# A change to a kernel

A Trainium2 kernel in raw Bass. Each change is traced through the code before it is run; then its result is given, and at the end why.

## The inputs

The reference program's inputs, by name, type and shape:

~~~text
L0_attn_x: float32 [2, 512, 512]
L0_attn_wq: float32 [512, 4096]
L0_attn_wk: float32 [512, 1024]
L0_attn_wv: float32 [512, 1024]
L0_attn_wo: float32 [4096, 512]
L0_ffn_router_w: float32 [512, 16]
L0_ffn_router_b: float32 [16]
L0_ffn_router_bias: float32 [16]
L0_ffn_ew1: float32 [16, 512, 128]
L0_ffn_eb1: float32 [16, 128]
L0_ffn_ew2: float32 [16, 512, 128]
L0_ffn_eb2: float32 [16, 128]
L0_ffn_ew3: float32 [16, 128, 512]
L0_ffn_eb3: float32 [16, 512]
L0_ffn_sw1: float32 [512, 256]
L0_ffn_sb1: float32 [256]
L0_ffn_sw2: float32 [512, 256]
L0_ffn_sb2: float32 [256]
L0_ffn_sw3: float32 [256, 512]
L0_ffn_sb3: float32 [512]
L0_c: float32 [2, 512]
L0_wmod: float32 [512, 3072]
L1_attn_wq: float32 [512, 512]
L1_attn_wk: float32 [512, 512]
L1_attn_wv: float32 [512, 512]
L1_attn_wo: float32 [512, 512]
L1_ffn_W: float32 [512, 512]
L1_ffn_b: float32 [512]
L1_ffn_Wq: float32 [256, 512]
L1_ffn_Wk: float32 [256, 512]
L1_ffn_A: float32 [8, 16, 512]
L1_ffn_Bm: float32 [8, 512, 16]
L1_c: float32 [2, 512]
L1_wmod: float32 [512, 3072]
~~~

## The kernel

This version passes the check below. Parts that the changes do not touch are left out, as marked.

~~~python
from contextlib import ExitStack
import numpy as np
import concourse.bass as bass
from concourse import mybir
F32 = mybir.dt.float32
F32R = mybir.dt.float32r
BF16 = mybir.dt.bfloat16
ALU = mybir.AluOpType
ACT = mybir.ActivationFunctionType
AX_X = mybir.AxisListType.X
P = 128
B, T, D = 2, 512, 512
KT = D // P
TT = T // P
# ... lines 15 to 17 left out
REP = H0 // KV0
PAIRS = KV0 // 2
E0, INTER, GROUPS = 16, 128, 4
EX = E0 + 2
# ... lines 22 to 24 left out
NEG = -1e30
# ... lines 26 to 57 left out
def three_passes(pe, out, left, right, k, start, stop):
    (lh, ll), (rh, rl) = left, right
    pe.matmul(out, lh, rh, start=start, stop=False)
    pe.matmul(out, lh, rl, start=False, stop=False)
    return pe.matmul(out, ll, rh, start=False, stop=stop)
# ... lines 63 to 66 left out
        self.eng, self.sem, self.n = eng, sem, 0
# ... lines 68 to 71 left out
class Modulation:
# ... lines 73 to 75 left out
        sb = lambda n, s: ctx.enter_context(nc.sbuf_tensor(f"{name}_{n}", s, F32))
# ... lines 77 to 128 left out
    def dve_columns(self, dve, pair):
# ... lines 130 to 136 left out
        link(dve.tensor_scalar(mod[:, m + 1, :], mod[:, m + 1, :], 1.0, None, ALU.add))
    def dve_gates(self, dve, gate):
        link, raw = self.link, self.row[0:B, 2:4, :]
        dve.wait_ge(self.row_out, 4)
        link(dve.tensor_scalar(gate[0:B, :, :], raw, 0.0, 2.0, ALU.is_ge, ALU.mult))
        link(dve.scalar_tensor_tensor(out=raw, in0=raw, scalar=-1.0, in1=raw, op0=ALU.mult, op1=ALU.max))
        link(dve.tensor_scalar(raw, raw, 0.25, None, ALU.max))
        link(dve.scalar_tensor_tensor(out=gate[0:B, :, :], in0=gate[0:B, :, :], scalar=-1.0, in1=raw,
                                      op0=ALU.add, op1=ALU.mult))
# ... lines 146 to 161 left out
class Norm:
    def __init__(self, nc, ctx, g, name, scale, shift, gate=None, x_dram=None, mod_ready=None, hf=None, xn=None):
        sb = lambda n, s, t=F32: ctx.enter_context(nc.sbuf_tensor(f"{name}_{n}", s, t))
        sem = lambda n: g.sem(f"{name}_{n}")
        self.g, self.scale, self.shift, self.gate = g, scale, shift, gate
# ... lines 167 to 183 left out
    def dve_stats(self, dve):
# ... lines 185 to 192 left out
        for b in range(B):
# ... lines 194 to 205 left out
            dve.tensor_scalar(self.var[:, h], self.mv[:, h, 1], EPS, None, ALU.add).then_inc(self.var_ready, 1)
# ... lines 207 to 210 left out
            link(dve.tensor_scalar(self.fix[:, h], self.fix[:, h], -0.5, 1.5, ALU.mult, ALU.add))
# ... lines 212 to 223 left out
    def act(self, act):
# ... lines 225 to 231 left out
        for b in range(B):
            for k in range(KT):
                act.wait_ge(self.turned, b * KT + k + 1)
                act.activation(self.hf[:, k, b * T:(b + 1) * T], g.bank[k][:, :], ACT.Identity,
                               scale=g.mod[:, self.scale, k * B + b:k * B + b + 1],
                               bias=g.mod[:, self.shift, k * B + b:k * B + b + 1]).then_inc(self.affine, 1)
# ... lines 238 to 251 left out
    def act_hi(self, act, n):
        b, k = divmod(n, KT)
# ... lines 254 to 256 left out
    def pool(self, pool):
        g = self.g
        if self.gate is not None:
            for t in range(NT):
# ... lines 261 to 263 left out
                pool.tensor_tensor(g.x[:, t, :], g.x[:, t, :], self.xn[:, t, :], ALU.add)\
# ... lines 265 to 270 left out
KINDS = ("S", "T", "PV", "O", "OUT", "PROJ", "V")
def attention_order(more):
# ... lines 273 to 281 left out
    for s in range(STEPS):
        extra = {}
        if s + 1 < STEPS or more:
            for x, at in zip((4, 0, 1, 2, 3), PROJ_AT):
                extra.setdefault(at, []).append(("PROJ", s + 1, x))
        if s == 0 or (s == STEPS - 1 and more):
            for t, at in enumerate(V_AT):
                extra.setdefault(at, []).append(("V", 1 if s == 0 else 0, t))
        for u in range(TT):
            before = (s, u - 1) if u else (s - 1, TT - 1)
            rest = tail(*before) if before[0] >= 0 else []
# ... lines 293 to 296 left out
            for h, (a, z) in enumerate(zip((0, *cuts), (*cuts, len(rest)))):
                if h < REP:
                    ops.append(("S", s, u, h))
# ... lines 300 to 312 left out
def layer0_attention(nc, g, chunks, wv_chunks, rope):
    with ExitStack() as ctx:
        g.sem = semaphores(nc, ctx)
        sb = lambda n, s, t=F32: ctx.enter_context(nc.sbuf_tensor(f"a0_{n}", s, t))
# ... lines 317 to 329 left out
        probs = sb("probs", [P, 2, REP, T])
# ... lines 331 to 333 left out
        ring = REP * 2
        negmax = sb("negmax", [P, ring])
        rowsum = sb("rowsum", [P, ring])
        rsum = sb("rsum", [P, ring])
        score_banks, turn_banks, out_bank, mm_banks = g.bank[0:3], g.bank[3:5], g.bank[5], g.bank[6:8]
        raw_in = [sem(f"raw_in{r}") for r in range(RAW)]
        table_in = sem("table_in")
        names = ("raw_hi", "split", "scores", "maxed", "exped", "rsummed", "normed", "turned_mm", "pt_hi_done",
                 "pt_done", "pv", "o_hi_done", "o_done", "out_mm", "zeroed", "proj_mm", "rotated", "roped",
                 "qk_hi_done", "qk_done", "v_mm", "v_hi_done")
        s_ = {n: sem(n) for n in names}
# ... lines 345 to 355 left out
        def weight_order(more):
            ops = attention_order(more)
            at = {op: n for n, op in enumerate(ops)}
            out = [(2 + 3 * h, ("O", h), 0) for h in range(REP)]
            for s in (0, 2):
                if s == 0 or more:
# ... lines 362 to 365 left out
            if more:
# ... lines 367 to 369 left out
        class Turn:
            def __init__(self, it, more=True, ahead=False):
                self.it, self.ahead, self.more = it, ahead, more
                self.ops = first_ops if ahead else attention_order(more)
                self.n = {}
                seen = {}
                m = -MM_AHEAD if ahead else 0
                for op in self.ops:
                    k = op[0]
                    self.n[op] = seen.get(k, 0)
                    seen[k] = self.n[op] + 1
                    if k == "PV" and op[2] == op[3]:
                        self.n["O", op[1], op[2]] = seen.get("O", 0)
                        seen["O"] = seen.get("O", 0) + 1
                    if k in MM:
                        self.n["MM", op] = m
                        m += 1
                self.weights = ([(0, w, 0) for w in W_AHEAD] if ahead else weight_order(more))
                for n, (_, w, kv) in enumerate(self.weights):
                    self.n["W", w, kv] = n - (len(W_AHEAD) if ahead else 0)
            def before(self, kind):
                if self.ahead:
                    return 0
                return self.it * PER[kind] + AHEAD.get(kind, 0)
            def done(self, *op):
                return self.before(op[0]) + (self.n[op] + 1)
            def bank(self, op):
                return self.n["MM", op] % 2
            def free(self, m):
                r = m % 2
                ahead = (MM_AHEAD + (1 if r else 0)) // 2
                n = m // 2 + 1 + ahead
                return freed[r], (n if self.ahead else self.it * (MM_PER // 2) + n)
            def evacuated(self, op):
                return self.free(self.n["MM", op])
            def chunk_in(self, c):
                r = c % RAW
                ahead = sum(x % RAW == r for x in range(-len(W_AHEAD), 0))
                n = c // RAW + 1 + ahead
                return raw_in[r], (n * 16 if self.ahead else self.it * (W_PER // RAW * 16) + n * 16)
            def split_count(self, c):
                n = c + 1 + len(W_AHEAD)
                return n if self.ahead else self.it * W_PER + n
# ... lines 413 to 443 left out
        def act_split(eng, tr, what, which, kv):
            c, hi, lo, src = chunk_views(tr, what, which, kv)
            if not tr.ahead:
                if what == "K":
                    eng.wait_ge(s_["proj_mm"], tr.done("PROJ", 2 * kv - 1, REP))
                elif what == "Q":
                    eng.wait_ge(s_["proj_mm"], tr.done("PROJ", 2 * kv - 1, which))
                elif what == "Vw":
                    eng.wait_ge(s_["v_mm"], tr.done("V", 1, TT - 1))
                elif kv == 0:
                    eng.wait_ge(s_["out_mm"], tr.before("OUT"))
                else:
                    eng.wait_ge(s_["out_mm"], tr.done("OUT", 1, TT - 1))
# ... lines 457 to 464 left out
        def pool_rope(eng, tr, op):
            eng.wait_ge(s_["rotated"], tr.done(*op))
            if not tr.ahead or tr.n[op] >= 2:
                eng.wait_ge(s_["qk_done"], tr.done(*op) - 2)
            eng.tensor_tensor(turned[:, rope_slot(tr, op), :], by_cos[:, :], by_sin[:, :], ALU.add)\
               .then_inc(s_["roped"], 1)
        def act_rope(eng, tr, op):
            _, s, x = op
            if not tr.ahead:
                eng.wait_ge(s_["scores"], tr.before("S") + (s - 1) * TT * REP)
            eng.wait_ge(s_["roped"], tr.done(*op))
            eng.activation(qk[0][:, s % 2, x, :], turned[:, rope_slot(tr, op), :], ACT.Copy)\
               .then_inc(s_["qk_hi_done"], 1)
        def pool_rope_lo(eng, tr, op):
            _, s, x = op
            eng.wait_ge(s_["qk_hi_done"], tr.done(*op))
# ... lines 481 to 483 left out
            items = [(at, 1, part, op) for at, part, op in pieces]
            items += [(n, 0, "split", w) for n, *w in tr.weights]
            return [x[2:] for x in sorted(items, key=lambda x: x[:2])]
        def pool_turn(eng, tr):
            work = [(n + lag, part, op) for n, op in enumerate(tr.ops) if op[0] == "PROJ"
                    for part, lag in (("rope", 2), ("lo", 5))]
            for part, op in with_weights(tr, work):
                if part == "split":
                    pool_split(eng, tr, *op[0], op[1])
                elif part == "rope":
                    pool_rope(eng, tr, op)
                else:
                    pool_rope_lo(eng, tr, op)
        def pe_turn(eng, tr):
            for op in tr.ops:
                kind = op[0]
                if kind in MM:
                    m = tr.n["MM", op]
                    bank = mm_banks[m % 2]
                    if not (tr.ahead and m < 2 - MM_AHEAD):
                        eng.wait_ge(*tr.free(m - 2))
                if kind == "PROJ":
                    _, s, x = op
                    b = s % B
                    w, key, kv = project_source(tr, op)
                    if tr.ahead:
                        eng.wait_ge(s_["split"], tr.split_count(tr.n["W", key, 0]))
                    elif s > 1:
                        eng.wait_ge(s_["split"], tr.split_count(tr.n["W", key, kv]))
                    cols = slice(b * T, (b + 1) * T)
                    for k in range(KT):
                        mm = three_passes(eng, bank[:, :], [t[:, k, :] for t in w],
                                          [t[:, k, cols] for t in (g.hh, g.hl)], k, k == 0, k == KT - 1)
                    mm.then_inc(s_["proj_mm"], 1)
                elif kind == "V":
                    _, b, t = op
                    if tr.ahead:
                        eng.wait_ge(s_["split"], tr.split_count(tr.n["W", ("Vw", 1), 0]))
                    elif b == 0:
                        eng.wait_ge(s_["split"], tr.split_count(tr.n["W", ("Vw", 1), 2]))
                    cols = slice(b * T + t * P, b * T + (t + 1) * P)
                    for k in range(KT):
                        mm = three_passes(eng, bank[:, 0:2 * HD0], [x[:, k, cols] for x in (g.hh, g.hl)],
                                          [x[:, k, :] for x in wv], k, k == 0, k == KT - 1)
                    mm.then_inc(s_["v_mm"], 1)
                elif kind == "OUT":
                    _, s, u = op
                    eng.wait_ge(s_["o_done"], tr.before("O") + tr.n["O", s, u] + 1)
                    eng.wait_ge(s_["split"], tr.split_count(tr.n["W", ("O", REP - 1), s // 2]))
                    slot = tr.n["O", s, u] % 2
                    for h in range(REP):
                        mm = three_passes(eng, bank[:, :], [t[:, slot, h * P:(h + 1) * P] for t in o],
                                          [t[:, h, :] for t in wo], h, h == 0, h == REP - 1)
                    mm.then_inc(s_["out_mm"], 1)
# ... lines 538 to 544 stand in the diff
                    elif u == 0:
                        eng.wait_ge(s_["qk_done"], tr.done("PROJ", s, h))
                    width = max(2 * P, (u + 1) * P)
# ... lines 548 to 556 stand in the diff
                    if j == 0:
                        eng.wait_ge(s_["normed"], tr.done("S", s, u, REP - 1))
                    eng.wait_ge(s_["pt_done"], tr.before("T") + max(n - 1, 0))
                    unit = s * TT + u
                    for h in range(REP):
                        mm = eng.transpose(turn_banks[n % 2][:, h * P:(h + 1) * P],
                                           probs[:, unit % 2, h, j * P:(j + 1) * P], g.ident[:, :])
                    mm.then_inc(s_["turned_mm"], 1)
                elif kind == "PV":
                    _, s, u, j = op
                    slot = tr.n["T", s, u, j] % 2
                    b, kv = s % B, s // 2
                    eng.wait_ge(s_["pt_done"], tr.done("T", s, u, j))
                    if j == 0:
                        if u == 0 and s == 0:
                            eng.wait_ge(*tr.free(-2))
                            eng.wait_ge(*tr.free(-1))
                        elif u == 0 and s == 1:
                            eng.wait_ge(*tr.evacuated(("V", 1, TT - 2)))
                            eng.wait_ge(*tr.evacuated(("V", 1, TT - 1)))
                        eng.wait_ge(s_["o_done"], tr.before("O") + tr.n["O", s, u])
                    three_passes(eng, out_bank[:, :], [t[:, b, j, kv * HD0:(kv + 1) * HD0] for t in v],
                                 [t[:, slot, :] for t in pt], 0, j == 0, j == u).then_inc(s_["pv"], 1)
        def act_turn(eng, tr):
            lags = {"S": [("exp", 0)], "T": [("hi", 0)], "PV": [("hi", 0)],
                    "PROJ": [("copy", 0), ("turned", 4)], "V": [("hi", 0)]}
            pieces = sorted((n + lag, m, part, op) for n, op in enumerate(tr.ops)
                            for m, (part, lag) in enumerate(lags.get(op[0], ())))
            for part, op in with_weights(tr, [(n, part, op) for n, _, part, op in pieces]):
                kind = op[0]
                if part == "split":
                    act_split(eng, tr, *op[0], op[1])
                elif part == "turned":
                    act_rope(eng, tr, op)
                elif kind == "PROJ":
                    n, slot = tr.n[op], rope_slot(tr, op)
                    eng.wait_ge(s_["proj_mm"], tr.done(*op))
                    if not (tr.ahead and n < 2):
                        eng.wait_ge(s_["rotated"], tr.done(*op) - 2)
                    eng.activation(plain[:, slot, :], mm_banks[tr.bank(op)][:, :], ACT.Copy,
                                   scale=float(HD0) ** -0.5 if op[2] < REP else 1.0)\
                       .then_inc(freed[tr.bank(op)], 1)
                elif kind == "V":
                    _, b, t = op
                    eng.wait_ge(s_["v_mm"], tr.done(*op))
                    if not tr.ahead:
                        eng.wait_ge(s_["pv"], tr.done("PV", 2, TT - 1, TT - 1) if b == 0 else tr.before("PV"))
                    eng.activation(v[0][:, b, t, :], mm_banks[tr.bank(op)][:, 0:2 * HD0], ACT.Copy)\
                       .then_inc(s_["v_hi_done"], 1)
                elif kind == "S":
                    _, s, u, h = op
# ... lines 608 to 621 stand in the diff
                    eng.wait_ge(s_["turned_mm"], tr.done(*op))
                    if n >= 2:
                        eng.wait_ge(s_["pv"], tr.before("PV") + (n - 1))
                    else:
                        eng.wait_ge(s_["pv"], tr.before("PV"))
                    eng.activation(pt[0][:, n % 2, :], turn_banks[n % 2][:, :], ACT.Copy)\
                       .then_inc(s_["pt_hi_done"], 1)
                elif kind == "PV" and op[2] == op[3]:
                    k = tr.n["O", op[1], op[2]]
                    eng.wait_ge(s_["pv"], tr.done(*op))
                    eng.wait_ge(s_["out_mm"], tr.before("OUT") + max(k - 1, 0))
                    eng.activation(o[0][:, k % 2, :], out_bank[:, :], ACT.Copy).then_inc(s_["o_hi_done"], 1)
        def dve_turn(eng, tr):
            lags = {"S": [("max", 1), ("norm", 3)], "T": [("lo", 1)], "PV": [("lo", 3)],
                    "PROJ": [("rotate", 3)],
                    "V": [("lo", 3)], "OUT": [("add", 4)]}
            for part, op in late(tr.ops, lags):
                kind = op[0]
                if kind == "PROJ":
                    n, slot = tr.n[op], rope_slot(tr, op)
                    eng.wait_ge(*tr.evacuated(op))
                    if not (tr.ahead and n == 0):
                        eng.wait_ge(s_["roped"], tr.done(*op) - 1)
                    half = HD0 // 2
                    eng.tensor_tensor(by_cos[:, :], plain[:, slot, :], table[:, 0, :], ALU.mult)
                    for a, z in ((0, half), (half, 0)):
                        last = eng.tensor_tensor(by_sin[z:z + half, :], plain[a:a + half, slot, :],
                                                 table[a:a + half, 1, :], ALU.mult)
                    last.then_inc(s_["rotated"], 1)
                elif kind == "V":
                    _, b, t = op
                    eng.wait_ge(s_["v_hi_done"], tr.done(*op))
                    eng.tensor_tensor(v[1][:, b, t, :], mm_banks[tr.bank(op)][:, 0:2 * HD0],
                                      v[0][:, b, t, :].bitcast(F32), ALU.subtract)\
# ... lines 656 to 665 stand in the diff
                    eng.wait_ge(s_["exped"], tr.done(*op))
                    eng.reciprocal(rsum[:, n % ring:n % ring + 1], rowsum[:, n % ring:n % ring + 1])\
                       .then_inc(s_["rsummed"], 1)
                    eng.wait_ge(s_["rsummed"], tr.done(*op))
                    p_ = probs[:, unit % 2, h, 0:(u + 1) * P]
                    eng.tensor_scalar(p_, p_, rsum[:, n % ring:n % ring + 1], None, ALU.mult)\
                       .then_inc(s_["normed"], 1)
                elif kind == "T":
                    n = tr.n[op]
                    eng.wait_ge(s_["pt_hi_done"], tr.done(*op))
                    eng.tensor_tensor(pt[1][:, n % 2, :], turn_banks[n % 2][:, :], pt[0][:, n % 2, :].bitcast(F32),
                                      ALU.subtract).then_inc(s_["pt_done"], 1)
                elif kind == "PV" and op[2] == op[3]:
                    k = tr.n["O", op[1], op[2]]
                    eng.wait_ge(s_["o_hi_done"], tr.before("O") + (k + 1))
                    eng.tensor_tensor(o[1][:, k % 2, :], out_bank[:, :], o[0][:, k % 2, :].bitcast(F32),
                                      ALU.subtract).then_inc(s_["o_done"], 1)
                elif kind == "OUT":
                    _, s, u = op
                    y = g.y[:, (s % B) * TT + u, :]
                    eng.wait_ge(s_["out_mm"], tr.done(*op))
                    eng.wait_ge(*(tr.evacuated(("OUT", s - 2, u)) if s >= 2 else tr.free(-1)))
                    eng.tensor_tensor(y, mm_banks[tr.bank(op)][:, :], y, ALU.add)\
# ... lines 689 to 698 stand in the diff
            sync.dma_start(table[:, :, :], rope).then_inc(table_in, 16)
            turns(sync, sync_turn)
        @block.gpsimd
        def _(pool):
            turns(pool, pool_turn)
        @block.tensor
        def _(pe):
            turns(pe, pe_turn)
        @block.scalar
        def _(act):
            turns(act, act_turn)
        @block.vector
        def _(dve):
            dve.memset(g.y[:, :, :], 0.0).then_inc(s_["zeroed"], 1)
            dve.wait_ge(s_["zeroed"], 1)
            dve.wait_ge(table_in, 16)
            turns(dve, dve_turn)
class Router:
    def __init__(self, nc, ctx, g, norm, bank, w, b, bias, descend):
        sb = lambda n, s: ctx.enter_context(nc.sbuf_tensor(f"r_{n}", s, F32))
        sem = lambda n: g.sem(f"r_{n}")
        self.g, self.norm, self.bank = g, norm, bank
        self.srcs = (w, b, bias, descend)
        self.w = sb("w", [P, KT, E0])
        self.b, self.bias, self.descend = (sb(n, [P, E0]) for n in ("b", "bias", "descend"))
        self.e, self.p, self.q, self.hit, self.kept = (sb(n, [P, NT, E0]) for n in ("e", "p", "q", "hit", "kept"))
        self.one, self.two = sb("one", [P, NT]), sb("two", [P, NT])
        self.gmax, self.keep, self.ghit, self.gq = (sb(n, [P, NT, GROUPS]) for n in ("gmax", "keep", "ghit", "gq"))
        self.loaded, self.logits, self.chain, self.shifted, self.exped = (
            sem(n) for n in ("loaded", "logits", "chain", "shifted", "exped"))
    def load(self, eng):
        for dst, src in zip((self.w[:, :, :], self.b[:, :], self.bias[:, :], self.descend[:, :]), self.srcs):
            eng.dma_start(dst, src).then_inc(self.loaded, 16)
    def pe(self, pe):
        pe.wait_ge(self.loaded, 64)
        for t in range(NT):
            if t % TT == 0:
                pe.wait_ge(self.norm.affine, (t // TT + 1) * KT)
            for k in range(KT):
                mm = pe.matmul(self.bank[:, t * E0:(t + 1) * E0], self.norm.hf[:, k, t * P:(t + 1) * P],
                               self.w[:, k, :], start=(k == 0), stop=(k == KT - 1))
        mm.then_inc(self.logits, 1)
    def act(self, act):
        act.wait_ge(self.shifted, 1)
        act.activation(self.e[:, :, :], self.e[:, :, :], ACT.Exp).then_inc(self.exped, 1)
    def dve(self, dve):
        g = self.g
        link = Chain(dve, self.chain)
        over = lambda x, n: x.unsqueeze(2).to_broadcast([P, NT, n])
        each = lambda x, n: x.unsqueeze(1).to_broadcast([P, NT, n])
        dve.wait_ge(self.logits, 1)
        dve.wait_ge(self.loaded, 64)
        link(dve.tensor_tensor(self.e[:, :, :], self.bank[:, 0:NT * E0].rearrange("p (t e) -> p t e", e=E0),
                               each(self.b[:, :], E0), ALU.add))
        link(dve.tensor_reduce(self.one[:, :], self.e[:, :, :], AX_X, ALU.max))
        dve.tensor_tensor(self.e[:, :, :], self.e[:, :, :], over(self.one[:, :], E0), ALU.subtract)\
           .then_inc(self.shifted, 1)
        dve.wait_ge(self.exped, 1)
        link(dve.tensor_reduce(self.one[:, :], self.e[:, :, :], AX_X, ALU.add))
        link(dve.reciprocal(self.two[:, :], self.one[:, :]))
        link(dve.tensor_tensor(self.p[:, :, :], self.e[:, :, :], over(self.two[:, :], E0), ALU.mult))
        link(dve.tensor_tensor(self.p[:, :, :], self.p[:, :, :], each(self.bias[:, :], E0), ALU.add))
        def best_two(values, work, hit, kept, n):
            for turn in range(2):
                src = values if turn == 0 else work
                link(dve.tensor_reduce(self.one[:, :], src, AX_X, ALU.max))
                link(dve.tensor_tensor(hit, src, over(self.one[:, :], n), ALU.is_equal))
                link(dve.tensor_tensor(hit, hit, each(self.descend[:, 0:n], n), ALU.mult))
                link(dve.tensor_reduce(self.two[:, :], hit, AX_X, ALU.max))
                link(dve.tensor_tensor(hit, hit, over(self.two[:, :], n), ALU.is_equal))
                if turn == 0:
                    link(dve.tensor_copy(kept, hit))
                    link(dve.scalar_tensor_tensor(out=work, in0=hit, scalar=NEG, in1=src,
                                                  op0=ALU.mult, op1=ALU.add))
                else:
                    link(dve.tensor_tensor(kept, kept, hit, ALU.add))
        link(dve.tensor_reduce(self.gmax[:, :, :].rearrange("p t a -> p (t a)"),
                               self.p[:, :, :].rearrange("p t (a e) -> p (t a) e", a=GROUPS), AX_X, ALU.max))
# ... lines 777 to 781 left out
        link(dve.tensor_scalar(self.keep[:, :, :], self.keep[:, :, :], -1.0, -NEG, ALU.add, ALU.mult))
        link(dve.tensor_tensor(by_group(self.q), by_group(self.q), wide, ALU.add))
# ... lines 784 to 786 left out
def layer0_experts(nc, g, chunks, biases, b3, next_c, next_wmod):
    with ExitStack() as ctx:
        g.sem = semaphores(nc, ctx)
        sb = lambda n, s, t=F32: ctx.enter_context(nc.sbuf_tensor(f"e0_{n}", s, t))
# ... lines 791 to 795 left out
        bias = sb("bias", [P, EX, 2])
# ... lines 797 to 806 left out
        s_ = {n: sem(n) for n in names}
# ... lines 808 to 847 left out
        def pool_turn(pool, it, more):
# ... lines 849 to 852 left out
            pool.tensor_copy(bias_now[:, :, :], bias[:, bass.ds(it * 2, 2), :]).then_inc(s_["bias_set"], 1)
            lo_expert(pool, 1, it * 2 + 1)
            if more:
                lo_expert(pool, 0, it * 2 + 2)
        def pe_turn(eng, it, more):
            for kind, p, b, ts in order:
                if kind == "H":
# ... lines 860 to 866 left out
                    if not more and p == 0:
                        eng.wait_ge(mod.chain, 4)
                    cols = slice(b * T, (b + 1) * T)
                    for c in range(2):
                        for k in range(KT):
                            mm = three_passes(eng, g.bank[2 * b + c][:, :], [t[:, p, c, k, :] for t in w12],
                                              [t[:, k, cols] for t in (g.hh, g.hl)], k, k == 0, k == KT - 1)
                    mm.then_inc(s_["up_mm"], 1)
                else:
# ... lines 876 to 878 left out
                    for (k, t) in tiles(p, b, ts):
                        eng.wait_ge(s_["added"], it * DOWNS + (k + NT - 3))
                        three_passes(eng, g.bank[4 + t % 4][:, :], [x[:, b, (t % TT) * P:(t % TT + 1) * P] for x in pr],
                                     [x[:, p, :] for x in w3], 0, True, True).then_inc(s_["down_mm"], 1)
        def act_turn(act, it, more):
# ... lines 884 to 887 left out
            def silu_of(p, b):
# ... lines 889 to 893 left out
                act.activation(silu[:, b, :], g.bank[2 * b][:, :], ACT.Silu, bias=bias_now[:, p, 0:1])\
# ... lines 895 to 903 left out
            if more:
# ... lines 905 to 907 left out
            if more:
                hi_expert(act, 0, it * 2 + 2, used_first, (2,))
        def dve_turn(eng, it, more):
# ... lines 911 to 914 left out
            for kind, p, b, ts in order:
                if kind == "H":
# ... lines 917 to 922 left out
                    eng.scalar_tensor_tensor(out=prod[:, b, :], in0=g.bank[2 * b + 1][:, :],
                                             scalar=bias_now[:, p, 1:2], in1=silu[:, b, :],
                                             op0=ALU.add, op1=ALU.mult).then_inc(s_["prod_done"], 1)
                    if (p, b) != (1, 1):
                        lo_product(eng, it, p, b)
                else:
                    for (k, t) in tiles(p, b, ts):
                        eng.wait_ge(s_["down_mm"], it * DOWNS + (k + 1))
                        eng.wait_ge(s_["added"], it * DOWNS + (k + 1))
                        eng.scalar_tensor_tensor(out=g.y[:, t, :], in0=g.bank[4 + t % 4][:, :],
                                                 scalar=gate_now[:, t, p:p + 1], in1=g.y[:, t, :],
                                                 op0=ALU.mult, op1=ALU.add).then_inc(s_["added"], 1)
                    if (p, b) == (0, 1) and ts[0] == half:
                        lo_product(eng, it, 1, 1)
        def turns(eng, body, between=lambda n: None):
            body(eng, 0, True)
            between(0)
            with eng.Fori(1, TURNS - 1) as it:
                body(eng, it, True)
            between(1)
            body(eng, TURNS - 1, False)
        block = ctx.enter_context(nc.Block())
        @block.sync
        def _(sync):
            sync.dma_start(bias[:, :, :], biases).then_inc(s_["small_in"], 16)
            sync.dma_start(b3_rows[:, :], b3).then_inc(s_["small_in"], 16)
            load_expert(sync, 0, 0, True)
            def body(eng, it, more):
                load_expert(eng, it * 2 + 1, it * 2 + 1, False)
                if more:
                    load_expert(eng, it * 2 + 2, it * 2 + 2, False)
                    for c in range(MOD_CHUNKS):
                        mod.load_chunk(eng, it * MOD_CHUNKS + c)
            turns(sync, body)
# ... lines 957 to 1004 left out
class Weights:
    def __init__(self, nc, ctx, g, name, items, ring):
        self.items, self.ring = items, ring
        self.raw = ctx.enter_context(nc.sbuf_tensor(f"{name}_raw", [P, ring, 512], F32))
        self.raw_in = [g.sem(f"{name}_raw_in{r}") for r in range(ring)]
        self.hi_done, self.split = g.sem(f"{name}_hi_done"), g.sem(f"{name}_split")
    def load(self, sync):
        for n, (src, _, _) in enumerate(self.items):
            if n >= self.ring:
                sync.wait_ge(self.split, n - self.ring + 1)
            sync.dma_start(self.raw[:, n % self.ring, :], src).then_inc(self.raw_in[n % self.ring], 16)
    def act(self, act, ns):
        for n in ns:
            act.wait_ge(self.raw_in[n % self.ring], (n // self.ring + 1) * 16)
            act.activation(self.items[n][1], self.raw[:, n % self.ring, :], ACT.Copy).then_inc(self.hi_done, 1)
    def pool(self, pool, ns):
        for n in ns:
            _, hi, lo = self.items[n]
            pool.wait_ge(self.hi_done, n + 1)
            pool.tensor_tensor(lo, self.raw[:, n % self.ring, :], hi.bitcast(F32), ALU.subtract).then_inc(self.split, 1)
def layer1_projections(nc, g, weights, rope1):
    with ExitStack() as ctx:
        g.sem = semaphores(nc, ctx)
        sb = lambda n, s, t=F32: ctx.enter_context(nc.sbuf_tensor(f"p1_{n}", s, t))
# ... lines 1029 to 1036 left out
        s_ = {n: sem(n) for n in ("trig_in", "mm", "cos_done", "even", "odd", "ones")}
# ... lines 1038 to 1046 left out
        def _(pool):
# ... lines 1048 to 1051 left out
            for n, (t, c) in enumerate(rotated):
# ... lines 1053 to 1058 left out
                pool.tensor_tensor(dst[:, :, 1], cos[:, :, 1], sin[:, :, 0], ALU.add).then_inc(s_["odd"], 1)
        @block.tensor
        def _(pe):
            rows.pe(pe)
            norm.pe(pe)
            for n, (t, c) in enumerate(pieces):
# ... lines 1065 to 1069 left out
                for k in range(KT):
                    mm = three_passes(pe, g.bank[4 + n % 4][:, :], [x[:, k, t * P:(t + 1) * P] for x in (g.hh, g.hl)],
# ... lines 1072 to 1074 left out
        def _(act):
# ... lines 1076 to 1079 left out
            for n, (t, c) in enumerate(pieces):
# ... lines 1081 to 1086 left out
                act.activation(by_cos[:, r % 2, :], g.bank[4 + n % 4][:, :], ACT.Copy,
                               scale=trig[:, c, 0, t % TT:t % TT + 1]).then_inc(s_["cos_done"], 1)
# ... lines 1089 to 1108 left out
def layer1_attention(nc, g, b):
    with ExitStack() as ctx:
        g.sem = semaphores(nc, ctx)
        sb = lambda n, s, t=F32: ctx.enter_context(nc.sbuf_tensor(f"a1{b}_{n}", s, t))
# ... lines 1113 to 1116 left out
        probs = sb("probs", [P, 2, TT, T])
# ... lines 1118 to 1120 left out
        negmax = sb("negmax", [P, 2, TT])
        rsum = sb("rsum", [P, 2, TT, 4])
        names = ("hi", "lo", "turn", "taken_a", "taken_v", "scores", "maxed", "exped", "pt_mm", "pt_a", "pt_v",
                 "pv", "out_t", "back", "rsummed", "normed")
        s_ = {n: sem(n) for n in names}
        SB = 3
        score_banks, back_bank, turn_banks, out_banks = g.bank[0:SB], g.bank[3], g.bank[4:6], g.bank[6:8]
# ... lines 1128 to 1145 left out
        def _(pe):
# ... lines 1147 to 1159 left out
            def score(h, u):
                n = h * TT + u
                if n >= SB:
                    pe.wait_ge(s_["exped"], n - SB + 1)
                rows = slice(SLOT * (h % 2), SLOT * (h % 2 + 1))
                w = max(2, u + 1) * P
                bank = score_banks[n % SB]
                pe.matmul(bank[:, 0:w], turned[0][rows, h // 2, u * P:(u + 1) * P], turned[1][rows, h // 2, 0:w],
                          start=True, stop=False)
                pe.matmul(bank[:, u * P:(u + 1) * P], g.eye16[:, :], g.mask[:, :], start=False, stop=True)\
                    .then_inc(s_["scores"], 1)
            def turn(h, n):
                pe.wait_ge(s_["exped"], (h + 1) * TT)
                k = 3 * h + n
                if k >= 2:
                    wait_turned_copy(pe, *divmod(k - 2, 3))
                for m, (j, u) in enumerate(STRIPS[n]):
                    mm = pe.transpose(turn_banks[k % 2][:, m * P:(m + 1) * P], probs[:, h % 2, u, j * P:(j + 1) * P],
# ... lines 1178 to 1224 left out
        def _(act):
# ... lines 1226 to 1251 left out
            for h in range(H1 + 1):
                for u in range(TT):
                    n = h * TT + u
                    if h < H1:
                        act.wait_ge(s_["maxed"], n + 1)
                        if h >= 2 and u == 0:
                            act.wait_ge(s_["pt_mm"], 3 * (h - 1))
                        act.activation(probs[:, h % 2, u, 0:(u + 1) * P], score_banks[n % SB][:, 0:(u + 1) * P],
                                       ACT.Exp, bias=negmax[:, h % 2, u:u + 1]).then_inc(s_["exped"], 1)
# ... lines 1261 to 1266 left out
        def _(dve):
# ... lines 1268 to 1299 left out
            for h in range(H1 + 1):
                for u in range(TT):
                    if h < H1:
                        n = h * TT + u
                        dve.wait_ge(s_["scores"], n + 1)
                        dve.tensor_reduce(negmax[:, h % 2, u:u + 1], score_banks[n % SB][:, 0:(u + 1) * P], AX_X,
                                          ALU.max, negate=True).then_inc(s_["maxed"], 1)
# ... lines 1307 to 1313 left out
def layer1_output(nc, outer, g, weights):
    with ExitStack() as ctx:
        g.sem = semaphores(nc, ctx)
        sb = lambda n, s, t=F32: ctx.enter_context(nc.sbuf_tensor(f"o1_{n}", s, t))
# ... lines 1318 to 1323 left out
        s_ = {n: sem(n) for n in ("turn", "hi", "lo", "mm", "gated", "summed")}
# ... lines 1325 to 1329 left out
        def _(pool):
            chunks.pool(pool, range(KT))
            for t in range(NT):
                pool.wait_ge(s_["gated"], t + 1)
                pool.tensor_tensor(g.x[:, t, :], g.x[:, t, :], gated[:, t % 2, :], ALU.add).then_inc(s_["summed"], 1)
        @block.tensor
        def _(pe):
# ... lines 1337 to 1345 left out
            for t in range(NT):
# ... lines 1347 to 1353 left out
                for k in range(KT):
                    mm = three_passes(pe, g.bank[2 + t % 4][:, :], [x[:, k, t * P:(t + 1) * P] for x in o],
# ... lines 1356 to 1384 left out
def layer1_experts(nc, g, rows, weights, a_w, b_w, bias_row, out_dram):
    with ExitStack() as ctx:
        g.sem = semaphores(nc, ctx)
        sb = lambda n, s, t=F32: ctx.enter_context(nc.sbuf_tensor(f"l1_{n}", s, t))
# ... lines 1389 to 1397 left out
        bias = sb("bias", [P, D])
# ... lines 1399 to 1407 left out
        names = ("small_in", "qk_mm", "a_mm", "k_copied", "chain", "scored", "exped",
                 "rs", "wt", "weighted", "turned", "t_hi", "t_lo", "b_mm", "bias_gated", "based", "gated", "final")
        s_ = {n: sem(n) for n in names}
# ... lines 1411 to 1413 left out
        def _(sync):
            for dst, src in ((aw[:, :, :], a_w), (bias[:, :], bias_row)):
# ... lines 1416 to 1423 left out
        def _(pool):
            chunks.pool(pool, range(2 * KT + 1))
            pool.wait_ge(s_["small_in"], 32)
            for b in range(B):
                pool.tensor_tensor(gated_bias[:, b, :], bias[:, :], rows.out[:, 1, b, :], ALU.mult)\
                    .then_inc(s_["bias_gated"], 1)
            pool.wait_ge(s_["bias_gated"], B)
            for t in range(NT):
                pool.wait_ge(norm.normed, t + 1)
                pool.tensor_tensor(g.x[:, t, :], g.x[:, t, :], gated_bias[:, t // TT, :], ALU.add)\
                    .then_inc(s_["based"], 1)
        @block.tensor
        def _(pe):
            def query_keys(t):
# ... lines 1438 to 1445 left out
                for k in range(KT):
                    mm = three_passes(pe, g.bank[3 + t % 2][:, :], [x[:, k, cols] for x in (g.hh, g.hl)],
                                      [x[:, 1, k, :] for x in w], k, k == 0, k == KT - 1)
                mm.then_inc(s_["qk_mm"], 1)
            def down_and_whole(t):
# ... lines 1451 to 1462 left out
                for k in range(KT):
                    mm = three_passes(pe, g.bank[t % 3][:, :], [x[:, k, cols] for x in (g.hh, g.hl)],
# ... lines 1465 to 1468 left out
            for t in range(NT):
# ... lines 1470 to 1480 left out
                three_passes(pe, g.bank[t % 3][:, :], [x[:, t % 2, :] for x in wht], [x[:, :] for x in bw],
                             0, False, True).then_inc(s_["b_mm"], 1)
        @block.scalar
        def _(act):
# ... lines 1485 to 1487 left out
            for t in range(NT):
# ... lines 1489 to 1494 left out
                act.activation(ex[:, t % 2, :], sc[:, t % 2, :], ACT.Exp, bias=mx[:, t % 2:t % 2 + 1],
                               scale=float(DK1) ** -0.5, accum_out=sm[:, t % 2:t % 2 + 1]).then_inc(s_["exped"], 1)
# ... lines 1497 to 1501 left out
        def _(dve):
# ... lines 1503 to 1506 left out
                dve.wait_ge(s_["t_hi"], t + 1)
                dve.tensor_tensor(wht[1][:, t % 2, :], g.bank[7][:, 0:P], wht[0][:, t % 2, :].bitcast(F32),
                                  ALU.subtract).then_inc(s_["t_lo"], 1)
            def finish(t):
                dve.wait_ge(s_["b_mm"], t + 1)
                dve.tensor_tensor(gated[:, t % 2, :], g.bank[t % 3][:, :], rows.out[:, 1, t // TT, :], ALU.mult)\
                   .then_inc(s_["gated"], 1)
                dve.wait_ge(s_["gated"], t + 1)
                dve.wait_ge(s_["based"], t + 1)
                if t >= 2:
                    dve.wait_ge(stored[t % 2], 16 * (t // 2))
                dve.tensor_tensor(final[:, t % 2, :], gated[:, t % 2, :], g.x[:, t, :], ALU.add)\
                   .then_inc(s_["final"], 1)
            for t in range(NT):
                p = t % 2
                dve.wait_ge(s_["k_copied"], t + 1)
                dve.tensor_tensor(qk[:, p, :], g.bank[3 + p][:, 0:E1 * DK1], k_sb[:, p, :], ALU.mult)\
                   .then_inc(s_["scored"], 1)
                dve.wait_ge(s_["scored"], t + 1)
                dve.tensor_reduce(sc[:, p, :], qk[:, p, :].rearrange("p (e d) -> p e d", e=E1), AX_X, ALU.add)\
                   .then_inc(s_["chain"], 1)
                dve.wait_ge(s_["chain"], 3 * t + 1)
                dve.tensor_reduce(mx[:, p:p + 1], sc[:, p, :], AX_X, ALU.max, negate=True).then_inc(s_["chain"], 1)
                dve.wait_ge(s_["chain"], 3 * t + 2)
                dve.tensor_scalar(mx[:, p:p + 1], mx[:, p:p + 1], float(DK1) ** -0.5, None, ALU.mult)\
                   .then_inc(s_["chain"], 1)
                dve.wait_ge(s_["exped"], t + 1)
                dve.reciprocal(rs[:, p:p + 1], sm[:, p:p + 1]).then_inc(s_["rs"], 1)
                dve.wait_ge(s_["rs"], t + 1)
                dve.tensor_scalar(wt[:, p, :], ex[:, p, :], rs[:, p:p + 1], None, ALU.mult).then_inc(s_["wt"], 1)
                dve.wait_ge(s_["wt"], t + 1)
                dve.wait_ge(s_["a_mm"], t + 1)
                if t >= 2:
                    dve.wait_ge(s_["turned"], t - 1)
                dve.tensor_tensor(wh[:, p, :].rearrange("p (e r) -> p e r", e=E1),
                                  g.bank[5 + p][:, 0:ER].rearrange("p (e r) -> p e r", e=E1),
                                  wt[:, p, :].unsqueeze(2).to_broadcast([P, E1, R1]), ALU.mult)\
                   .then_inc(s_["weighted"], 1)
                split_turned(t)
                if t:
                    finish(t - 1)
            finish(NT - 1)
def build(nc, a, out):
    with ExitStack() as ctx:
        sb = lambda n, s, t=F32: ctx.enter_context(nc.sbuf_tensor(n, s, t))
        g = Shared()
        g.bank = [ctx.enter_context(nc.psum_tensor(f"bank{i}", [P, 512], F32)) for i in range(8)]
        g.y = sb("y", [P, NT, D])
        def operands(scope, name):
            g.hh, g.hl = (scope.enter_context(nc.sbuf_tensor(f"h_{p}_{name}", [P, KT, B * T], F32R))
                          for p in ("hi", "lo"))
        g.mod = sb("mod", [P, 6, KT * B])
        g.pick = sb("pick", [B, B, P])
# ... lines 1560 to 1565 stand in the diff
        operands(part, "attention0")
        with ExitStack() as ph:
            sem = g.sem = semaphores(nc, ph)
            g.x = ph.enter_context(nc.sbuf_tensor("x_first", [P, NT, D], F32))
            mod = Modulation(nc, ph, g, "m0", a["c0"], a["wmod0"], g.bank[4:8])
            norm = Norm(nc, ph, g, "n0", 1, 0, x_dram=a["x"], mod_ready=(mod.chain, 2))
            gate = ph.enter_context(nc.sbuf_tensor("gate_first", [B, 2, D], F32))
            zeroed, eyed, picked, stored = (sem(n) for n in ("zeroed", "eyed", "picked", "stored"))
            block = ph.enter_context(nc.Block())
            @block.sync
            def _(sync):
                mod.load_c(sync)
                norm.load(sync, range(TT))
                mod.load(sync, 0)
                mod.load(sync, 1)
                norm.load(sync, range(TT, NT))
                for n in range(2, 6):
                    mod.load(sync, n)
                sync.wait_ge(mod.chain, 6)
                sync.dma_start(a["gate0"], gate[0:B, :, :]).then_inc(stored, 16)
                sync.wait_ge(stored, 16)
            @block.gpsimd
            def _(pool):
# ... lines 1589 to 1595 stand in the diff
                pool.wait_ge(eyed, 2)
                pool.tensor_copy(g.pick[:, :, :], g.ident[0:B, 0:B].unsqueeze(2).to_broadcast([B, B, P]))\
# ... lines 1598 to 1603 stand in the diff
                norm.act(act)
            @block.tensor
            def _(pe):
                pe.wait_ge(eyed, 2)
                mod.pe_rows(pe, (0, 1))
                mod.pe_columns(pe, (0, 1))
                norm.pe(pe)
                mod.pe_rows(pe, range(2, 6))
                mod.pe_columns(pe, (4, 5))
            @block.vector
            def _(dve):
                norm.dve_stats(dve)
                mod.dve_rows(dve, (0, 1))
                mod.dve_columns(dve, 0)
                norm.dve_split(dve)
                mod.dve_rows(dve, (2, 3))
                mod.dve_gates(dve, gate)
                mod.dve_rows(dve, (4, 5))
                mod.dve_columns(dve, 1)
        layer0_attention(nc, g, a["chunks"], a["wv_chunks"], a["rope"])
        part.close()
        g.gate0, g.gate1 = (sb(f"gate{l}", [B, 2, D]) for l in (0, 1))
        g.x = sb("x", [P, NT, D])
        part = ctx.enter_context(ExitStack())
        g.gates = part.enter_context(nc.sbuf_tensor("gates", [P, NT, EX], F32))
        operands(part, "experts")
        with ExitStack() as ph:
            sem = g.sem = semaphores(nc, ph)
            gate_in = sem("gate_in")
            rows = GateRows(nc, ph, g, "rows0", g.gate0, (0,), g.bank[6:8])
            norm = Norm(nc, ph, g, "n1", 4, 3, gate=rows, x_dram=a["x"])
            router = Router(nc, ph, g, norm, g.bank[4], a["router_w"], a["router_b"], a["router_bias"], a["descend"])
            block = ph.enter_context(nc.Block())
            @block.sync
            def _(sync):
                sync.dma_start(g.gate0[0:B, :, :], a["gate0"]).then_inc(gate_in, 16)
                norm.load(sync)
            @block.gpsimd
            def _(pool):
                norm.pool(pool)
            @block.scalar
            def _(act):
                router.load(act)
                norm.act(act)
                router.act(act)
            @block.tensor
            def _(pe):
                pe.wait_ge(gate_in, 16)
                rows.pe(pe)
                norm.pe(pe)
                router.pe(pe)
            @block.vector
            def _(dve):
# ... lines 1657 to 1674 left out
def lay_out(i):
# ... lines 1676 to 1693 left out
    wvc = np.empty((PAIRS, 2, P, 512), np.float32)
    for pr in range(PAIRS):
# ... lines 1696 to 1698 left out
    a["wv_chunks"] = wvc.reshape(PAIRS * 2, P, 512)
# ... lines 1700 to 1740 left out
~~~

## The check

Each version is built for the chip and then run in the instruction-level simulator with its race detector on. The run must end, and the outputs must be finite and agree with the reference within bounds. A version can fail by a data race, a semaphore race, a deadlock, NaN or inf, wrong values, a read of memory that it has not written, or a refusal by the build. The simulator fills memory that was never written with NaN and refuses most reads of bytes that still belong to an earlier tile. The race detector takes semaphore waits and drains, with what follows from them, as order. Queue order serves between TensorE's matmuls and transposes, except in the row-tile case below; on another engine it does not order a compute instruction's write after an earlier compute instruction's read, whatever the distance. It also counts as data races, when nothing orders them, two engines on one PSUM bank and 32-partition quadrant, reads included; two matmuls from different row tiles of one tiling mode into one bank and quadrant; and two Pool instructions in which different Q7 cores both read or both write the same 16 partitions, the cores being counted from each operand's start partition. A wait on an engine's compute instruction covers its earlier compute instructions. Most reads of SBUF or PSUM bytes last written under another tensor's name are refused, padding included.

## Change 1, to the kernel above

~~~diff
--- before.py
+++ after.py
@@ -538,7 +538,7 @@
                 elif kind == "S":
                     _, s, u, h = op
                     n = tr.n[op]
-                    eng.wait_ge(s_["exped"], tr.before("S") + max(n - 2, 0))
+                    eng.wait_ge(s_["maxed"], tr.before("S") + max(n - 2, 0))
                     if s == 0:
                         if u == 0 and h == 0:
                             eng.wait_ge(s_["qk_done"], tr.before("PROJ"))
@@ -548,9 +548,7 @@
                     q = [t[:, s % 2, h, u * P:(u + 1) * P] for t in qk]
                     kk = [t[:, s % 2, REP, 0:width] for t in qk]
                     bank = score_banks[n % 3]
-                    three_passes(eng, bank[:, 0:width], q, kk, 0, True, False)
-                    eng.matmul(bank[:, u * P:(u + 1) * P], g.eye16[:, :], g.mask[:, :], start=False, stop=True)\
-                       .then_inc(s_["scores"], 1)
+                    three_passes(eng, bank[:, 0:width], q, kk, 0, True, True).then_inc(s_["scores"], 1)
                 elif kind == "T":
                     _, s, u, j = op
                     n = tr.n[op]
@@ -608,14 +606,8 @@
                     n, unit = tr.n[op], s * TT + u
                     w = (u + 1) * P
                     eng.wait_ge(s_["maxed"], tr.done(*op))
-                    if h == 0:
-                        if unit >= 2:
-                            s2, u2 = divmod(unit - 2, TT)
-                            eng.wait_ge(s_["turned_mm"], tr.done("T", s2, u2, u2))
-                        else:
-                            eng.wait_ge(s_["turned_mm"], tr.before("T"))
-                    eng.activation(probs[:, unit % 2, h, 0:w], score_banks[n % 3][:, 0:w], ACT.Exp,
-                                   bias=negmax[:, n % ring:n % ring + 1],
+                    p_ = probs[:, unit % 2, h, 0:w]
+                    eng.activation(p_, p_, ACT.Exp, scale=-1.0, bias=negmax[:, n % ring:n % ring + 1],
                                    accum_out=rowsum[:, n % ring:n % ring + 1]).then_inc(s_["exped"], 1)
                 elif kind == "T":
                     n = tr.n[op]
@@ -656,10 +648,19 @@
                        .then_inc(freed[tr.bank(op)], 1)
                 elif part == "max":
                     _, s, u, h = op
-                    n = tr.n[op]
+                    n, unit = tr.n[op], s * TT + u
+                    w = (u + 1) * P
                     eng.wait_ge(s_["scores"], tr.done(*op))
-                    eng.tensor_reduce(negmax[:, n % ring:n % ring + 1], score_banks[n % 3][:, 0:(u + 1) * P],
-                                      AX_X, ALU.max, negate=True).then_inc(s_["maxed"], 1)
+                    if h == 0:
+                        if unit >= 2:
+                            s2, u2 = divmod(unit - 2, TT)
+                            eng.wait_ge(s_["turned_mm"], tr.done("T", s2, u2, u2))
+                        else:
+                            eng.wait_ge(s_["turned_mm"], tr.before("T"))
+                    eng.tensor_tensor_reduce(out=probs[:, unit % 2, h, 0:w], in0=score_banks[n % 3][:, 0:w],
+                                             in1=g.shade[:, TT * P - w:], scale=-1.0, scalar=-NEG, op0=ALU.add,
+                                             op1=ALU.min, accum_out=negmax[:, n % ring:n % ring + 1])\
+                       .then_inc(s_["maxed"], 1)
                 elif part == "norm":
                     _, s, u, h = op
                     n, unit = tr.n[op], s * TT + u
@@ -689,10 +690,8 @@
                        .then_inc(freed[tr.bank(op)], 1)
         def turns(eng, body):
             body(eng, Turn(-1, ahead=True))
-            body(eng, Turn(0))
-            with eng.Fori(1, PAIRS - 1) as it:
-                body(eng, Turn(it))
-            body(eng, Turn(PAIRS - 1, more=False))
+            for it in range(PAIRS):
+                body(eng, Turn(it, more=it < PAIRS - 1))
         block = ctx.enter_context(nc.Block())
         @block.sync
         def _(sync):
@@ -1560,6 +1559,7 @@
         g.ident = sb("ident", [P, P])
         g.eye16 = sb("eye16", [P, P], BF16)
         g.mask = sb("mask", [P, P], BF16)
+        g.shade = sb("shade", [P, TT * P], BF16)
         g.passed = ctx.enter_context(nc.semaphore("passed"))
         g.ready = ctx.enter_context(nc.semaphore("ready"))
         part = ctx.enter_context(ExitStack())
@@ -1589,7 +1589,8 @@
                 pool.memset(g.ident[:, :], 0.0).then_inc(zeroed, 1)
                 pool.memset(g.eye16[:, :], 0.0).then_inc(zeroed, 1)
                 pool.memset(g.mask[:, :], 0.0).then_inc(zeroed, 1)
-                pool.wait_ge(zeroed, 3)
+                pool.memset(g.shade[:, :], 0.0).then_inc(zeroed, 1)
+                pool.wait_ge(zeroed, 4)
                 for eye in (g.ident, g.eye16):
                     pool.affine_select(out=eye[:, :], in_=eye[:, :], compare_op=ALU.not_equal, fill=1.0,
                                        base=0, pattern=[[-1, P]], channel_multiplier=1).then_inc(eyed, 1)
@@ -1598,6 +1599,9 @@
                     .then_inc(picked, 1)
                 pool.affine_select(out=g.mask[:, :], in_=g.mask[:, :], compare_op=ALU.is_ge, fill=NEG,
                                    base=0, pattern=[[-1, P]], channel_multiplier=1).then_inc(g.ready, 1)
+                pool.affine_select(out=g.shade[:, (TT - 1) * P:], in_=g.shade[:, (TT - 1) * P:],
+                                   compare_op=ALU.is_ge, fill=NEG, base=0, pattern=[[-1, P]],
+                                   channel_multiplier=1).then_inc(g.ready, 1)
             @block.scalar
             def _(act):
                 mod.act(act)
~~~

### Trace

1. Hunks in order.
 - PE "S" wait: `exped` becomes `maxed`, same count; governs `score_banks[n % 3]`.
 - PE "S" body: the mask matmul goes; `scores` is raised by the third pass, now with `stop=True`.
 - ACT "S": the `turned_mm` wait goes; the input becomes `probs` in place, with `scale=-1.0`.
 - DVE "max": takes over the `turned_mm` wait; one `tensor_tensor_reduce` reads the score bank and `g.shade`, writes `probs` and `negmax`, raises `maxed`.
 - `turns`: `Fori` becomes a Python loop.
 - `build`: new `g.shade`, [P, 512] BF16, 1 KiB per partition.
 - Pool setup: memset of `shade`, `zeroed` wait 3 to 4, another `affine_select`, a second `g.ready` increment.

2. Score bank reuse. Op n writes bank n % 3 after `maxed >= before("S") + max(n - 2, 0)`. For n = 3 the count is 1 above the base, so the max of n = 0 is done, and that was bank 0's last user. For n = 30 the count is 28, so ops 0 to 27 are done, including 27. For n = 0, 1, 2 the count is `before("S")`, every S of earlier turns. Does anything else still read the bank? ACT's exp now reads `p_`, and the new DVE instruction is the only reader. `maxed` follows that read, so bank and quadrant are never shared.

3. What did PE gain from `exped` that it loses? A wait on ACT covered earlier ACT instructions. PE's other dependencies on ACT are reached otherwise, for example `pt` by `pt_done` (DVE waits `pt_hi_done` first), `o` by `o_done` (after `o_hi_done`), `qk` by `qk_done` (Pool waits `qk_hi_done`), mm banks by `tr.free`. The transposes wait `normed`, and DVE waits `exped` before it. No PE access is left uncovered.

4. PE accumulation. `three_passes(..., 0, True, True)` starts with `start=True` on `bank[:, 0:width]` and accumulates twice over the same columns. The Trainium skill says the first matmul of a group must clear the written bits and the rest add, which holds here. At u = 0 width is 256 and DVE reads w = 128; at u = 3 both are 512. One bank holds 512 fp32. TensorE completes matmuls in program order, so `scores` on the third pass covers the first two.

5. `probs` reuse, now by DVE. Slot `unit % 2` was last used by unit - 2: exp on ACT, normalisation on DVE, transposes on PE. At h = 0 DVE waits `turned_mm` for `("T", s2, u2, u2)`, the last transpose group of that unit. For unit 5 that is unit 3: s2 = 0, u2 = 3, j = 3. The first T of that unit waited `normed` of its h = 3, which followed `exped`. So all three engines are finished with the slot. The h = 1 to 3 writes follow on the same DVE queue after the wait, and the wait covers all h because each T transposes every h. Units 0 and 1 wait `before("T")`, all transposes of earlier turns; for turn 0 that is zero, and nothing was there.

6. Could the moved wait lock DVE against PE? DVE waits `scores` for S(s, u, 0) first. PE issues in order, and the transposes of unit - 2 belong to the tail issued in the preceding unit's section: in `attention_order`, `before` for unit u - 1 is u - 2. They precede S(s, u, 0) in `tr.ops`, so a met `scores` wait means `turned_mm` is already met. The new wait adds no blocking. The PE wait on `maxed` needs only the max of n - 3, whose lag of 1 places it earlier than before, when exp came after it. No new cycle appears.

7. `negmax` ring of 8. PE used to be held by `exped` and no longer is. Can DVE write `negmax[n % 8]` while ACT still reads op n - 8? DVE's "norm" of n - 8 has lag 3 and waits `exped` for it; "max" of n has lag 1. At least 8 ops separate the two S entries, so norm(n - 8), at least five positions before S n, precedes max(n) on the DVE queue. DVE has therefore waited for that exp. `rowsum[n % 8]` on ACT: exp n waits `maxed` n, which comes after DVE's reciprocal of n - 8. Both rings remain ordered.

8. In-place chain on `probs`: DVE write, `maxed`; ACT read and write, `exped`; DVE norm after `exped` and its own `rsummed`; PE after `normed`. Every handover carries a semaphore.

9. Arithmetic. Taking the instruction as (in0 op0 in1) times scale, then reduced by op1 from `scalar`: out = -(score + shade); accumulator = min(1e30, min out) = -max of the masked scores. Exp gets -1.0 * out + negmax = score + shade - max. Masked entries give about -1e30 and exp 0. The sign agrees with the old `negate=True`. Were the scale applied before op0, the masked columns would win the min; the Trainium skill does not say, but the chosen `min`, `-NEG` and `scale=-1.0` fit only the first reading.

10. Shape of `shade`. `g.shade[:, TT * P - w:]` has w columns: 384 to 511 at u = 0, 0 to 511 at u = 3. The triangle sits in the last 128, which is the diagonal block `u*P:(u+1)*P` of the score row. Its `affine_select` has the same pattern as `g.mask`. The old mask was added only on that block, so the zeros elsewhere agree.

11. Legality. in0 is PSUM fp32, in1 SBUF BF16, out and accumulator SBUF fp32; one tensor input from PSUM is permitted on VectorE, and all operands start at partition 0. The second input's dtype is its own. Nothing printed shows whether the builder takes these keyword names; only a small risk remains there.

12. Who writes `shade` before the first DVE read? Pool memsets all 512 columns, waits `zeroed >= 4`, then selects the last block in place. Is DVE in the attention block ordered after that? `g.ready` is not waited on in the printed lines. However, before the first S, PE waits `qk_done` and DVE waits `roped` in the ahead turn from the second PROJ on; Pool's rope work raises `roped` later on the same queue. A wait on it covers the earlier Pool instructions, and `scores` carries the same order through PE. The read is ordered without relying on the block boundary.

13. `g.ready` now reaches 2. Both increments come from Pool in queue order, and the mask's increment is still first. A wait for 1 would still mean the mask is set. Any such wait stands in lines left out. `zeroed` has four increments from Pool and one printed wait for all four.

14. `turns`. The loop gives `Turn(0)` with `more=True`, the middle turns with `more=True`, and `Turn(PAIRS - 1, more=False)`, the same sequence as before. Plain integers were already used for the first and last turns, so `before`, `free` and `chunk_in` accept them. Counts do not change.

15. Space grows by 1 KiB per partition; the total cannot be formed from the printed lines.

16. Weighing. No certain fault was found. The riskiest new access is DVE's write of `probs` while an older unit may still be transposed; `eng.wait_ge(s_["turned_mm"], tr.done("T", s2, u2, u2))` closes it. Remaining doubts are the reduce instruction's acceptance and scale order, the hidden use of `g.ready`, and space. The forecast is a pass.

Verdict before the run: it passes the check (chance of passing: 77 in 100).

### Result

The version passed the check. It also gave the right result on a Trainium2 chip.

## Why change 1 passed

A near version was refused by the build:

~~~text
AssertionError: ran out of SBUF while allocating tensor a0_table (dt.float32[128, 2, 512]); need 4096B, have 3744B (base=225600, top=229344)
  line 1738, in program: build(nc, a, out)
  line 1629, in build: layer0_attention(nc, g, a["chunks"], a["wv_chunks"], a["rope"])
  line 333, in layer0_attention: table = sb("table", [P, 2, T])
  line 316, in <lambda>: sb = lambda n, s, t=F32: ctx.enter_context(nc.sbuf_tensor(f"a0_{n}", s, t))
~~~

From that version to this one:

~~~diff
--- before.py
+++ after.py
@@ -691,8 +691,6 @@
         def turns(eng, body):
             body(eng, Turn(-1, ahead=True))
-            body(eng, Turn(0))
-            with eng.Fori(1, PAIRS - 1) as it:
-                body(eng, Turn(it))
-            body(eng, Turn(PAIRS - 1, more=False))
+            for it in range(PAIRS):
+                body(eng, Turn(it, more=it < PAIRS - 1))
         block = ctx.enter_context(nc.Block())
         @block.sync
@@ -1562,5 +1560,5 @@
         g.eye16 = sb("eye16", [P, P], BF16)
         g.mask = sb("mask", [P, P], BF16)
-        g.shade = sb("shade", [P, TT * P])
+        g.shade = sb("shade", [P, TT * P], BF16)
         g.passed = ctx.enter_context(nc.semaphore("passed"))
         g.ready = ctx.enter_context(nc.semaphore("ready"))
~~~

It holds because every handover of the changed path carries a semaphore. The easiest data fault was DVE writing `probs` over a slot whose older unit was still being transposed. The moved `eng.wait_ge(s_["turned_mm"], tr.done("T", s2, u2, u2))` keeps that off, and PE may reuse a score bank after `maxed`, since the only reader left is the DVE instruction that raises it.

The narrowest margin is space, and the near run shows it. There `g.shade = sb("shade", [P, TT * P])` took the default F32: 512 × 4 = 2048 bytes per partition. The message, from the allocation of `a0_table`, says "need 4096B, have 3744B", 352 bytes short. Here `g.shade = sb("shade", [P, TT * P], BF16)` takes 1024 bytes, so the base falls from 225600 to 224576 and 4768 bytes stand free. The table leaves 672, from which the printed `negmax`, `rowsum` and `rsum` take 32 data bytes each. The rule, from the message, is that allocations must not run past 229344. BF16 is enough because the zeros are exact and the masked entry need only be hugely negative.

The other differing lines unroll `turns`; the allocation failure does not concern them.

The trace in hindsight. Steps 2, 5 and 12 decided the ordering: bank reuse after `maxed`, slot reuse after `turned_mm`, and `shade` written earlier on Pool's queue than the rope work. Step 15 left space open, "the total cannot be formed from the printed lines"; the near message now supplies it as far as the table, with 672 bytes left after it, so the 1 KiB growth mattered more than the trace weighed. The pass also settles step 11's doubt on the builder and step 9's guess on the scale order, as far as right values show. Step 6 leaned on the left-out `tail` and step 7 on the left-out `late`; step 13 left unseen waits on `g.ready` open, and the race detector reported none.

To carry over. When a change adds a long-lived SBUF constant, count its bytes at its dtype against the fullest later phase, since F32 instead of BF16 alone overran here. When a write moves to another engine, check that the slot's reuse wait moves with it.
